# A change to a kernel

A Trainium2 kernel in raw Bass. Each change is traced through the code before it is run; then its result is given, and at the end why.

## The inputs

From the reference program:

~~~python
kernel_name = 'mk_prb_d1_jaxref_r4_e54384'
_drawn_inputs = setup_inputs
def setup_inputs(seed: int=0):
    np.random.seed(seed)
    _w = jnp.asarray
    def _L0_attn_setup():
        import jax, jax.numpy as jnp
        import numpy as np
        NUM_HEADS = 16
        ROPE_BASE = 10000.0
        def _rotate_half(x):
            xr = x.reshape(*x.shape[:-1], -1, 2)
            x1, x2 = (xr[..., 0], xr[..., 1])
            return jnp.stack((-x2, x1), axis=-1).reshape(x.shape)
        def _rope(x):
            hd = x.shape[-1]
            n = x.shape[-2]
            inv_freq = 1.0 / ROPE_BASE ** (jnp.arange(0, hd, 2, dtype=jnp.float32) / hd)
            freqs = jnp.outer(jnp.arange(n, dtype=jnp.float32), inv_freq)
            freqs = jnp.repeat(freqs, 2, axis=-1)
            return x * jnp.cos(freqs) + _rotate_half(x) * jnp.sin(freqs)
        key = jax.random.key(seed)
        k0, k1, k2 = jax.random.split(key, 3)
        B, N, D = (2, 512, 256)
        X = jax.random.normal(k0, (B, N, D), jnp.float32)
        Wqkv = jax.random.normal(k1, (D, 3 * D), jnp.float32) * D ** (-0.5)
        Wout = jax.random.normal(k2, (D, D), jnp.float32) * D ** (-0.5)
        bout = jnp.zeros((D,), jnp.float32)
        return {'X': X, 'Wqkv': Wqkv, 'Wout': Wout, 'bout': bout}
    _L0_attn_in = _L0_attn_setup()
    def _L0_ffn_setup():
        import jax, jax.numpy as jnp
        import numpy as np
        NUM_TRUE = 8
        NUM_NULL = 2
        NUM_EXPERTS = NUM_TRUE + NUM_NULL
        TOP_K = 2
        key = jax.random.key(seed)
        k0, k1, k2 = jax.random.split(key, 3)
        B, S, D = (4, 512, 256)
        inputs = jax.random.normal(k0, (B, S, D), dtype=jnp.float32)
        gate_w = jax.random.normal(k1, (NUM_EXPERTS, D), dtype=jnp.float32) * 0.02
        gate_b = jnp.zeros((NUM_EXPERTS,), dtype=jnp.float32)
        expert_w = jax.random.normal(k2, (NUM_TRUE, D, D), dtype=jnp.float32) * 0.02
        expert_b = jnp.zeros((NUM_TRUE, D), dtype=jnp.float32)
        return {'inputs': inputs, 'gate_w': gate_w, 'gate_b': gate_b, 'expert_w': expert_w, 'expert_b': expert_b}
    _L0_ffn_in = _L0_ffn_setup()
    _d = {'L0_attn_X': _L0_attn_in['X'], 'L0_attn_Wqkv': _L0_attn_in['Wqkv'], 'L0_attn_Wout': _L0_attn_in['Wout'], 'L0_attn_bout': _L0_attn_in['bout'], 'L0_ffn_gate_w': _L0_ffn_in['gate_w'], 'L0_ffn_gate_b': _L0_ffn_in['gate_b'], 'L0_ffn_expert_w': _L0_ffn_in['expert_w'], 'L0_ffn_expert_b': _L0_ffn_in['expert_b']}
    _x0 = _d['L0_attn_X']
    _d['L0_attn_X'] = jax.random.normal(jax.random.fold_in(jax.random.key(seed), 1), (2, 2048, 256), dtype=_x0.dtype)
    del _x0
    return _d
def setup_inputs(seed=0):
    import zlib
    import numpy as np
    out = dict(_drawn_inputs(seed))
    spreads = {'L0_attn_bout': (0.0, 0.1), 'L0_ffn_gate_b': (0.0, 0.1), 'L0_ffn_expert_b': (0.0, 0.1)}
    factors = {}
    for name, (base, spread) in spreads.items():
        noise = np.random.default_rng([zlib.crc32(name.encode()), seed]).standard_normal(out[name].shape)
        drawn = base * np.exp(spread * noise) if base else spread * noise
        out[name] = jnp.asarray(drawn.astype(out[name].dtype))
    for name, factor in factors.items():
        out[name] = (out[name] * factor).astype(out[name].dtype)
    return out
~~~

## The kernel

This version passes the check below. Parts that the changes do not touch are left out, as marked.

~~~python
from contextlib import ExitStack
import numpy as np
import concourse.bass as bass
from concourse import mybir
ALU = mybir.AluOpType
ACT = mybir.ActivationFunctionType
AX = mybir.AxisListType
F32 = mybir.dt.float32
BF16 = mybir.dt.bfloat16
U32 = mybir.dt.uint32
F16 = mybir.dt.float16
P = 128
B, N, D = 2, 2048, 256
HEADS, HD = 16, 16
EXPERTS, GATES = 8, 10
# ... lines 16 to 18 left out
TT = N // P
TILES = B * TT
CH = 512
CT = CH // P
CHUNKS = N // CH
QKT = 2 * D // P
HG = 4
GROUPS = B * HEADS // HG
# ... lines 27 to 29 left out
SIDES = 2
PAIRS = HG // SIDES
ROW0 = P // SIDES
PR = 3 * HD
MR = 2
# ... lines 35 to 38 left out
ONE = 1
# ... lines 40 to 42 left out
def load_heads(engine, qk_s, into, of, parts, chunks, g, done):
    for a in range(SIDES):
        hs = slice(a * PAIRS, (a + 1) * PAIRS)
        for n, p in enumerate(parts):
            for odd in range(2):
                at = a * ROW0 + n * HD + odd * (HD // 2)
                engine.dma_start(into[at:at + HD // 2, chunks, :, :].rearrange("r c q n -> r c (q n)"),
                                 qk_s[of, p, chunks, odd, g, :, hs, :].rearrange("c d q n -> d c (q n)")).then_inc(done, 16)
Q_PARTS, K_PARTS = (0, 0, 1), (0, 1, 0)
LOADS = 3 * SIDES * 2
def project(nc, x, wqk, wvg, we, be, bout, gb, cos, sin, qk_s, v_s, we_s, be_s, xd, ys, acc, xn, escale, idx, unscale, etab, bo,
            hot, ge, eye, later, identf, identh, lane, number, at, Qs, Ks):
    with ExitStack() as ctx:
        sb = lambda n, s, d=F32: ctx.enter_context(nc.sbuf_tensor(n, s, d))
        sems = []
        def sem(n):
            sems.append(ctx.enter_context(nc.semaphore(n)))
            return sems[-1]
        pair = lambda n: [sem(f"{n}{i}") for i in range(2)]
# ... lines 62 to 108 left out
        psT = ctx.enter_context(nc.psum_tensor("psT", [P, 2, CH], F32))
        psQ = ctx.enter_context(nc.psum_tensor("psQ", [P, 2, CH], F32))
        psV = ctx.enter_context(nc.psum_tensor("psV", [P, CT, CH], F32))
        x_in = [ctx.enter_context(nc.semaphore(f"x_in{i}")) for i in range(B * CHUNKS)]
        w2_in = [ctx.enter_context(nc.semaphore(f"w2_in{i}")) for i in range(2)]
        be_in = ctx.enter_context(nc.semaphore("be_in"))
# ... lines 115 to 130 left out
        e_stored = pair("e_stored")
# ... lines 132 to 135 left out
        v_stored = pair("v_stored")
# ... lines 137 to 158 left out
        tables = sem("tables")
# ... lines 160 to 164 left out
        LAST = NB * CHUNKS - 1
        block = ctx.enter_context(nc.Block())
        @block.sync
        def _(sp):
            def load_x(s, into):
                j, b = divmod(s, NB)
                sp.dma_start(acc[:, b * TT + j * CT:b * TT + (j + 1) * CT, :],
# ... lines 172 to 185 left out
            for s in range(4, NB * CHUNKS):
# ... lines 187 to 194 left out
            def stores(s, j, b):
# ... lines 196 to 203 left out
            for j in range(CHUNKS):
                for b in range(NB):
                    e = 2 * j + b
                    sp.wait_ge(xn_ok, ONE + e + 1)
                    sp.dma_start(xd[(b * TT + j * CT) * P:(b * TT + (j + 1) * CT) * P, :].rearrange("(t p) d -> p t d", p=P),
                                 xn[:, b * TT + j * CT:b * TT + (j + 1) * CT, :]).then_inc(spare, 16)
                    stores(e, j, b)
# ... lines 211 to 213 left out
            for b in range(2):
                sp.wait_ge(v_stored[b], ONE + 16 * CHUNKS)
                sp.wait_ge(e_stored[b], ONE + 16 * EXPERTS // 2)
            for k in range(QKT):
                sp.wait_ge(part_stored[k], ONE + 16 * NB * CHUNKS)
# ... lines 219 to 221 left out
            sp.wait_ge(spare, ONE + 16 * (2 + NB * CHUNKS))
        @block.gpsimd
        def _(pool):
# ... lines 225 to 255 left out
            nc.gpsimd.iota(lane[:, :], pattern=[[1, P]], base=0, channel_multiplier=0,
                           allow_small_or_imprecise_dtypes=True).then_inc(tables, 1)
            for i in range(2):
                nc.gpsimd.iota(number[:, i * TT:(i + 1) * TT], pattern=[[P, TT]], base=-i * TT * P, channel_multiplier=1,
                               allow_small_or_imprecise_dtypes=True).then_inc(tables, 1)
# ... lines 261 to 266 left out
            nc.gpsimd.memset(identf[:, :], 0.0).then_inc(pool_b, 1)
            nc.gpsimd.memset(identh[:, :], 0.0).then_inc(pool_b, 1)
            pool.wait_ge(pool_b, ONE + 4)
            for a in range(SIDES):
                rows = slice(a * ROW0, (a + 1) * ROW0)
                for i in range(2):
                    pool.wait_ge(const_b, ONE + 2 * (2 * a + i))
                    nc.gpsimd.affine_select(out=later[rows, i, :], in_=later[rows, i, :], compare_op=ALU.is_ge, fill=LOW,
                                            base=i * ROW0, pattern=[[-1, P]], channel_multiplier=1).then_inc(const_b, 1)
                    pool.wait_ge(const_b, ONE + 2 * (2 * a + i) + 1)
                    nc.gpsimd.affine_select(out=eye[rows, i, :], in_=eye[rows, i, :], compare_op=ALU.not_equal, fill=1.0,
                                            base=i * ROW0, pattern=[[-1, P]], channel_multiplier=1).then_inc(const_b, 1)
            pool.wait_ge(const_b, ONE + 4 * SIDES)
            for unit in (identf, identh):
                nc.gpsimd.affine_select(out=unit[:, :], in_=unit[:, :], compare_op=ALU.not_equal, fill=1.0, base=0,
                                        pattern=[[-1, P]], channel_multiplier=1).then_inc(const_b, 1)
            pool.wait_ge(const_b, ONE + 4 * SIDES + 2)
# ... lines 284 to 301 left out
            for j in range(CHUNKS):
# ... lines 303 to 315 left out
        def _(act):
# ... lines 317 to 323 left out
            def copy_v(s, j, b):
# ... lines 325 to 330 left out
                nc.scalar.activation(lg[:, bass.ds(b * TT + j * CT, CT), :], psV[:, :, D:D + GATES], ACT.Copy,
                                     scale=g_scale).then_inc(lg_ok, 1)
            def normal_x(s, j, b):
                act.wait_ge(less_ok, ONE + s + 1)
                for t in range(CT):
                    tile = j * CT + b * TT + t
                    ins = nc.scalar.activation(xn[:, tile, :], acc[:, tile, :], ACT.Identity, bias=less[b][:, t:t + 1],
# ... lines 338 to 348 left out
            for parts, whole, cols, of in QKV_PARTS:
                nc.scalar.activation(parts[:, 0, :, cols], whole[:, :, cols], ACT.Copy, scale=wscale[:, of:of + 1]
# ... lines 351 to 383 left out
            for j in range(CHUNKS):
                body(j, j == 0, j == CHUNKS - 1)
# ... lines 386 to 391 left out
            load_heads(act, qk_s, Ks[0], 1, K_PARTS, slice(0, CHUNKS), 0, ahead_in)
            load_heads(act, qk_s, Qs[0], 0, Q_PARTS, slice(0, CHUNKS), 0, ahead_in)
        @block.vector
        def _(dve):
            def tile_of(j, b, t):
                return acc[:, bass.ds(j * CT + b * TT + t, 1), :].rearrange("p o d -> p (o d)")
# ... lines 398 to 418 left out
            def scales(at, cols, ps):
                nc.vector.tensor_reduce(wexp[:, cols], ps, AX.X, ALU.max).then_inc(w_step, 1)
                dve.wait_ge(w_step, ONE + at + 1)
                nc.vector.tensor_scalar_max(wexp[:, cols], wexp[:, cols], 1e-28).then_inc(w_step, 1)
                dve.wait_ge(w_step, ONE + at + 2)
                nc.vector.tensor_single_scalar(wexp[:, cols].bitcast(U32), wexp[:, cols].bitcast(U32), 0x7F800000,
                                               ALU.bitwise_and).then_inc(w_step, 1)
                dve.wait_ge(w_step, ONE + at + 3)
                nc.vector.tensor_scalar_mul(unscale[:, cols], wexp[:, cols], 2.0 ** -14 / XSCALE).then_inc(w_step, 1)
                nc.vector.tensor_scalar(wscale[:, cols].bitcast(U32), wexp[:, cols].bitcast(U32), -1.0,
                                        float((2 * 127 + 14) << 23), ALU.mult, ALU.add).then_inc(w_step, 1)
            def max_qkv():
                for whole, cols, of in ((wqk_sb, slice(0, 2 * D), OF_QK), (wvg_sb, slice(0, D), OF_V),
                                        (wvg_sb, slice(D, D + GATES), OF_G)):
                    ins = nc.vector.tensor_reduce(wmax[:, of:of + 1], whole[:, :, cols], AX.XY, ALU.max,
# ... lines 434 to 438 left out
            def scale_qkv():
# ... lines 440 to 443 left out
                for n, (parts, whole, cols, of) in enumerate(QKV_PARTS):
                    dve.wait_ge(wh_ok, ONE + n + 1)
                    nc.vector.scalar_tensor_tensor(out=parts[:, 1, :, cols], in0=whole[:, :, cols],
                                                   scalar=wscale[:, of:of + 1], in1=parts[:, 0, :, cols],
# ... lines 448 to 514 left out
            for j in range(CHUNKS):
                body(j, j == 0, j == CHUNKS - 1)
# ... lines 517 to 566 left out
            ahead = psV[:, 0, 0:TILES * EXPERTS].rearrange("p (t e) -> p t e", e=EXPERTS)
            dve.wait_ge(exp_ok, ONE + 1)
            step(nc.vector.tensor_tensor(lg[:, :, true], ahead, row(first[:, 0, :], EXPERTS), ALU.add))
# ... lines 570 to 583 left out
            step(nc.vector.tensor_copy(at[:, :, :], cut[:, :, :]))
# ... lines 585 to 591 left out
        def _(pe):
            def transposes(s, j, b):
                pe.wait_ge(xn_ok, ONE + s + 1)
                pe.wait_ge(xl_ok, ONE + KC * s)
                for k in range(KC):
                    for t in range(CT):
                        ins = pe.transpose(psT[:, k, t * P:(t + 1) * P], xn[:, j * CT + b * TT + t, k * P:(k + 1) * P],
# ... lines 599 to 605 left out
            def values(s, b):
                pe.wait_ge(lg_ok, ONE + s)
                for t in range(CT):
                    rows = slice(t * P, (t + 1) * P)
                    product(psV[:, t, 0:D + GATES], lambda x, w, k: xp[b][:, x, k, rows], lambda x, w, k: wvp[:, w, k, :]
                            ).then_inc(vg_ps, 1)
            def queries(s, b, q):
                pe.wait_ge(rope_ok[(q + 2) % QKT], ONE + s + q // 2)
                cols = slice(q * P, (q + 1) * P)
                product(psQ[:, q % 2, :], lambda x, w, k: wqp[:, w, k, cols], lambda x, w, k: xp[b][:, x, k, :]
# ... lines 616 to 639 left out
            for j in range(CHUNKS):
                body(j, j == CHUNKS - 1)
# ... lines 642 to 656 left out
def attend(nc, qk_s, v_s, we_s, be_s, xd, ys, wout, escale, idx, unscale, etab, Qs, Ks, Vs, xn, acc, hot, ge, eye, later, identf,
           identh, wo, on, wsel, bo, second, lane, number, at):
    with ExitStack() as ctx:
        sb = lambda n, s, d=F32: ctx.enter_context(nc.sbuf_tensor(n, s, d))
        sems = []
        def sem(n):
            sems.append(ctx.enter_context(nc.semaphore(n)))
            return sems[-1]
        pair = lambda n: [sem(f"{n}{i}") for i in range(2)]
        each = lambda n, m: [[sem(f"{n}{i}{c}") for c in range(m)] for i in range(2)]
        NPR = 4
# ... lines 668 to 679 left out
        minus = flat[:, 13 * CH:14 * CH].bitcast(F16).rearrange("p (q n) -> p q n", q=PAIRS)
        joined = [flat[:, (14 + i) * CH:(15 + i) * CH].bitcast(BF16).rearrange("p (a n) -> p a n", a=SIDES) for i in range(2)]
        probs = [sb(f"probs{i}", [P, HG, CH]) for i in range(NPR)]
        ones = sb("ones", [P, CH], F16)
        MQ = HG * CT
        KB = CHUNKS
        blk = sb("blk", [P, CHUNKS * MQ, KB])
        nm = sb("nm", [P, SIDES, MQ // SIDES])
# ... lines 688 to 698 left out
        SB = 3
        psS = ctx.enter_context(nc.psum_tensor("psS", [P, SB, CH], F32))
        psP = ctx.enter_context(nc.psum_tensor("psP", [P, 2, 2 * CH], F32))
        psO = ctx.enter_context(nc.psum_tensor("psO", [P, CH], F32))
        q_in = each("q_in", 2)
        k_in = each("k_in", 2)
        v_in = pair("v_in")
        m_in = each("m_in", CHUNKS)
        blank = ctx.enter_context(nc.semaphore("blank"))
        one_rows = sem("one_rows")
        s_ps = sem("s_ps")
        s_read = [sem(f"s_read{i}") for i in range(SB)]
# ... lines 711 to 714 left out
        HALVES = SIDES
        item_ps = pair("item_ps")
        item_ok = pair("item_ok")
# ... lines 718 to 720 left out
        lists_ok = sem("lists_ok")
        ids_step = sem("ids_step")
        ids_ok = sem("ids_ok")
        x_got = [ctx.enter_context(nc.semaphore(f"x_got{i}")) for i in range(2)]
        x_high = sem("x_high")
        x_split = sem("x_split")
        e_in = pair("e_in")
        y_stored = pair("y_stored")
        y_in = [ctx.enter_context(nc.semaphore(f"y_in{i}")) for i in range(2)]
        gate_step_b = sem("gate_step_b")
        bout_ok = sem("bout_ok")
        bt_ok = sem("bt_ok")
# ... lines 733 to 739 stand in the diff
        def tiles(c):
            whole = [(i / (CT * c - 1), i) for i in range(CT * c)]
            return [kt for _, kt in sorted(whole + [((d + 0.1) / CT, CT * c + d) for d in range(CT)])]
        units = [(c, kt) for c in WALK for kt in tiles(c)]
        NU = len(units)
        diag = [kt - CT * c if kt >= CT * c else None for c, kt in units]
        q0s = [0 if d is None else d * P for d in diag]
        ends = [u for u in range(NU) if u == NU - 1 or units[u + 1][0] != units[u][0]]
        HEAD = [i % SIDES * PAIRS + i // SIDES for i in range(HG)]
        PV0 = ONE + NPR
        DG = sum(d is not None for d in diag)
        MLOADS = 16 * SIDES
        def of_chunk(ahead, c):
            head, full = [], []
            for qt in range(c * CT, c * CT + CT):
                w = (qt % CT + 1) * P
                if 2 * w <= CH:
                    head.append(("q", ahead, qt, 0, PAIRS, c, w, True))
                else:
                    head += [("q", ahead, qt, p, 1, c, w, True) for p in range(PAIRS)]
                full += [("q", ahead, qt, p, 1, kc, CH, False) for kc in range(c) for p in range(PAIRS)]
# ... lines 761 to 763 left out
        def with_m(chunks, carried):
            seq = []
            for ahead, c in chunks:
                its = of_chunk(ahead, c)
# ... lines 768 to 770 left out
                carried = (ahead, c)
            return seq
        first_order = with_m([(1, 3), (1, 0)], None)
        JOINED = CHUNKS - 1
        joins = [x for x in first_order if x[0] == "q" and not x[7] and x[5] == 0]
        first_items = [x for x in first_order if not (x[0] == "q" and not x[7] and x[5] == 1)]
        NF = len(first_items)
        EG = MTILES_USED // 2 // 4
        PE_ORDER = {
# ... lines 780 to 790 left out
            "behind": (
# ... lines 792 to 803 left out
        def order_of(kind):
# ... lines 805 to 808 left out
            order, ns, nv, half, pairs = [], SB, 0, None, dict(x=0, y=0, r=0)
# ... lines 810 to 827 left out
            assert not queue and not outs and nv == NU and ns == NU * HG + (SB if more else 0)
            assert kind != "experts" or pairs == dict(x=EG, y=EG, r=0)
            return order
        KINDS = ("plain", "route", "experts", "behind", "last")
        orders = {kind: order_of(kind) for kind in KINDS}
        KIND = ["plain", "route"] + ["experts"] * 4 + ["behind", "last"]
        def is_item(order, at):
            x = order[at]
            return x[0] in "mor" or x[0] == "q" and any(y[:-1] == x[:-1] for y in order[:at])
        lists = {kind: [x for at, x in enumerate(orders[kind]) if is_item(orders[kind], at)] for kind in KINDS}
        NI = {kind: len(lists[kind]) for kind in KINDS}
        assert all(NI[kind] % 2 == 0 for kind in ("plain", "route", "experts", "behind"))
# ... lines 840 to 844 left out
        for i in range(SB):
            NTH["s", 0, 0, i] = len(NTH)
        for g in range(GROUPS):
            for x in orders[KIND[g]]:
                if x[0] == "s":
                    NTH[("s", g) + x[1:] if x[1] < NU else ("s", g + 1, 0, x[2])] = len(NTH)
                elif x[0] in "xy":
                    NTH[x[0], EG * (g - 2) + x[1]] = len(NTH)
        def wait_read(engine, k):
            engine.wait_ge(s_read[k % SB], ONE + k // SB + 1)
        BEFORE = [sum(NI[kind] // 2 for kind in KIND[:g]) for g in range(GROUPS)]
        def uses(g, n):
            return BEFORE[g] + (NF + n) // 2
        def pair_of(g, i):
            return (EG * (g - 2) + i) % 2, (EG * (g - 2) + i) // 2
# ... lines 860 to 866 stand in the diff
            HC = CHUNKS // 2
            def load_q(g, r, half):
                load_heads(sp, qk_s, Qs[r], 0, Q_PARTS, slice(half * HC, (half + 1) * HC), g, q_in[r][half])
            def load_k(g, r, half):
                load_heads(sp, qk_s, Ks[r], 1, K_PARTS, slice(half * HC, (half + 1) * HC), g, k_in[r][half])
            def load_v(g, r, half):
                ts = slice(half * HC * CT, (half + 1) * HC * CT)
                w = g % (HEADS // HG) * HG * VW
                sp.dma_start(Vs[r][:, ts, :], v_s[g // (HEADS // HG), :, ts, w:w + HG * VW]).then_inc(v_in[r], 16)
            def load(g, r, half):
# ... lines 877 to 879 left out
            def store_m(slot, count, turn, r, c):
                sp.wait_ge(item_ok[slot], ONE + count + 1)
                for a in range(SIDES):
                    sp.dma_start(Qs[r][a * ROW0 + PR:a * ROW0 + PR + MR, c, :, :].rearrange("r q n -> r (q n)"),
                                 nmT[turn % 2][a * MROWS // SIDES:(a + 1) * MROWS // SIDES, :]).then_inc(m_in[r][c], 16)
# ... lines 885 to 895 left out
            for r in range(2):
                for a in range(SIDES):
                    sp.dma_start(Ks[r][a * ROW0 + PR:a * ROW0 + PR + MR, :, :, :].rearrange("r c q n -> r (c q) n"),
                                 ones[0:MR, :].unsqueeze(1).to_broadcast([MR, CHUNKS * PAIRS, CH])
# ... lines 900 to 902 left out
            n = first_items.index(("m", 1, 3))
# ... lines 904 to 907 left out
            for g in range(GROUPS):
# ... lines 909 to 911 left out
                for at, x in enumerate(order):
# ... lines 913 to 921 left out
                    elif x[0] == "pv" and x[1] in ends and units[x[1]][0] in FREED and g < GROUPS - 2:
                        u = x[1]
                        sp.wait_ge(pv_ok, PV0 + NU * g + u + 1)
# ... lines 925 to 931 left out
                    n += is_item(order, at)
            sp.wait_ge(wo_in, ONE + 16)
        @block.gpsimd
        def _(pool):
            for every in sems:
                pool.sem_inc(every, PV0 if every is pv_ok else ONE)
            def mask(g, u):
                for h in range(HG):
                    wait_read(pool, NTH["s", g, u, h])
                v = probs[u % NPR][:, :, q0s[u]:q0s[u] + P]
# ... lines 942 to 951 left out
            def tables(n):
                nc.gpsimd.tensor_scalar(at_row[:, n, :], lane[:, :], at[:, 1, n:n + 1], None, ALU.is_equal
                                        ).then_inc(lists_ok, 1)
                t = n % TILES
                nc.gpsimd.tensor_scalar(at_tile[:, n, :], lane[:, 0:MTILES], at[:, 0, n:n + 1], number[:, t:t + 1],
                                        ALU.is_equal, ALU.mult).then_inc(lists_ok, 1)
# ... lines 958 to 961 left out
                                                 ).then_inc(x_got[n % 2], 16)
            def split(n):
                pool.wait_ge(x_got[n % 2], 16 * 2 * (n // 2 + 1))
                if n >= 2:
                    pool.wait_ge(s_ps, ONE + NTH["x", n - 2] + 1)
                rows = xt[n % 2].rearrange("p t d -> p (t d)")
                nc.gpsimd.tensor_copy(xs[n % 2][:, 0, :], rows).then_inc(x_high, 1)
                pool.wait_ge(x_high, ONE + n + 1)
                nc.gpsimd.tensor_tensor(xs[n % 2][:, 1, :], rows, xs[n % 2][:, 0, :], ALU.subtract).then_inc(x_split, 1)
                if n + 2 < MTILES_USED // 2:
# ... lines 972 to 978 stand in the diff
                    split(0)
                for x in [("s", 0, i) for i in range(SB)] + orders[KIND[g]]:
                    if x[0] == "s" and x[2] == HG - 1 and x[1] < NU:
                        u = x[1]
                        if diag[u] is not None:
# ... lines 984 to 990 stand in the diff
                        if g == 1 and u == ends[1]:
                            pool.wait_ge(ids_ok, ONE + 1)
                            for i in range(2):
                                nc.gpsimd.memset(bt[i], 0.0).then_inc(bt_ok, 1)
                            for n in range(2):
                                fetch(n)
                        if (g, u) in fetched:
                            passed(g, u)
                            if fetched[g, u] == (0, 0):
                                for i in range(2):
                                    pool.wait_ge(y_stored[i], ONE + 16 * EG * 2)
                                    pool.wait_ge(e_in[i], ONE + 16 * LOADS_E * EG * 2)
                            elif fetched[g, u] == (0, 1):
                                pool.wait_ge(pv_ok, PV0 + NU * g)
# ... lines 1005 to 1010 left out
        def _(act):
            exp_scale = act.alloc_register("exp_scale")
            act.reg_load(exp_scale, escale[0:1, 0:1].bitcast(U32))
            def body(g):
                    order = orders[KIND[g]]
                    def copy_out(n):
                        act.wait_ge(pv_ok, PV0 + NU * g + ends[n] + 1)
                        act.wait_ge(r_ok, ONE + max(CHUNKS * g + n - 1, 0))
                        nc.scalar.copy(ot[n % 2][:, :], psO[:, :]).then_inc(o_copied, 1)
                    def probabilities(u, i):
                        h, k, q0 = HEAD[i], NTH["s", g, u, i], q0s[u]
                        if i == 0:
                            act.wait_ge(pv_ok, PV0 + NU * g + u + 1 - NPR)
                        act.wait_ge(s_ps, ONE + k + 1)
                        nc.scalar.activation(probs[u % NPR][:, h, q0:CH], psS[:, k % SB, q0:CH], ACT.Exp,
                                             scale=exp_scale).then_inc(s_read[k % SB], 1)
                        if i == HG - 1 and u - COPY_LAG in ends:
                            copy_out(ends.index(u - COPY_LAG))
                        if i == HG - 1 and u == NU - 1:
                            copy_out(CHUNKS - 1)
                    for i in range(SB):
                        probabilities(0, i)
                    for x in order:
                        if x[0] == "s" and x[1] < NU:
                            probabilities(x[1], x[2])
                        elif x[0] in "xy":
                            k = NTH[x[0], EG * (g - 2) + x[1]]
                            buf, before = pair_of(g, x[1])
                            act.wait_ge(s_ps, ONE + k + 1)
                            if x[0] == "x":
                                nc.scalar.copy(xT[buf].rearrange("p w n -> p (w n)"), psS[:, k % SB, :].bitcast(F16)
                                               ).then_inc(s_read[k % SB], 1)
                            else:
                                act.wait_ge(y_stored[buf], ONE + 16 * before)
                                nc.scalar.copy(yt[buf], psS[:, k % SB, :]).then_inc(s_read[k % SB], 1)
            for a in range(SIDES):
# ... lines 1047 to 1057 stand in the diff
                body(g)
        @block.vector
        def _(dve):
            MS = 3
            def parts(turn, c, waits):
                at = MS * turn
                for slot, count in waits:
                    dve.wait_ge(item_ok[slot], ONE + count + 1)
                halves = nmp[:, 0:MROWS].rearrange("p (a i m) -> p a i m", a=SIDES, i=MR)
                nc.vector.tensor_reduce(nm[:, :, :].rearrange("p a m -> p (a m)"), blk[:, c * MQ:(c + 1) * MQ, :], AX.X,
                                        ALU.max, negate=True).then_inc(m_step, 1)
                dve.wait_ge(m_step, ONE + at + 1)
                nc.vector.tensor_scalar_mul(halves[:, :, 0, :], nm[:, :, :], MSCALE).then_inc(m_step, 1)
                dve.wait_ge(m_step, ONE + at + 2)
                nc.vector.scalar_tensor_tensor(out=halves[:, :, 1, :], in0=nm[:, :, :], scalar=MSCALE,
                                               in1=halves[:, :, 0, :], op0=ALU.mult, op1=ALU.subtract
                                               ).then_inc(m_step, 1)
            def reduce(item, slot):
                qt, p, np_, kc, w = item[2:7]
                row = qt // CT * MQ + p * CT + qt % CT
                if np_ == 1:
                    out = blk[:, row:row + MQ // SIDES + 1:MQ // SIDES, kc]
                    src = psP[:, slot, :].rearrange("p (a n) -> p a n", a=SIDES)[:, :, 0:w]
                else:
                    out = blk[:, row:row + (HG - 1) * CT + 1:CT, kc]
                    src = psP[:, slot, :].rearrange("p (a q n) -> p (a q) n", a=SIDES, q=PAIRS)[:, :, 0:w]
# ... lines 1084 to 1090 stand in the diff
                                                         in1=apart(n)[:, a, :], scale=1.0, scalar=LOW, op0=ALU.add,
                                                         op1=ALU.max, accum_out=blk[:, row, 0:1])
                ins.then_inc(item_ok[slot], 1)
            def turned(slot, turn):
                nc.vector.tensor_copy(nmT[turn % 2][:, :], psP[0:MROWS, slot, :].bitcast(F16)[:, 0:P]).then_inc(item_ok[slot], 1)
            def normalise(j, r, n, c, slot):
                at = CHUNKS * (2 * j + r) + n
                t = psP[:, slot, 0:CH].rearrange("p (t h w) -> p t h w", t=CT, h=HG)
                nc.vector.reciprocal(rs[:, n % 2, :, :], t[:, :, :, HD]).then_inc(r_ok, 1)
                dve.wait_ge(r_ok, ONE + at + 1)
                dst = on[:, bass.ds(j, 1), c * CT:(c + 1) * CT, r * GR:(r + 1) * GR].rearrange("p o t (h w) -> p (o t) h w", h=HG)
                nc.vector.tensor_tensor(dst, t[:, :, :, 0:HD],
                                        rs[:, n % 2, :, :].unsqueeze(3).to_broadcast([P, CT, HG, HD]), ALU.mult
                                        ).then_inc(item_ok[slot], 1)
# ... lines 1105 to 1110 left out
            for n, item in enumerate(first_items):
                dve.wait_ge(item_ps[n % 2], ONE + HALVES * (n // 2 + 1))
                if item[0] == "m":
                    turned(n % 2, 0)
                    continue
                if item in joins:
                    reduce_joined(item, n % 2, joins.index(item))
                else:
                    reduce(item, n % 2)
                c = item[2] // CT
                if not any(x[0] == "q" and x[2] // CT == c for x in first_items[n + 1:]):
                    parts((3, 0).index(c), c, [(k % 2, k // 2) for k in (n - 1, n)])
            def list_rows(i, slot, count):
                ps = psP[:, slot, 0:MTILES]
                if i == 0:
                    nc.vector.tensor_copy(listed, ps).then_inc(item_ok[slot], 1)
                    dve.wait_ge(item_ok[slot], ONE + count + 1)
                    dve.sem_inc(carrier, 1)
                    return
                nc.vector.tensor_tensor(listed, ps, listed, ALU.add).then_inc(item_ok[slot], 1)
                dve.wait_ge(item_ok[slot], ONE + count + 1)
# ... lines 1132 to 1170 left out
            def add_first():
                dve.wait_ge(y_in[0], 16 * TILES)
                dve.wait_ge(bout_ok, ONE + TILES)
                for t in range(TILES):
                    nc.vector.scalar_tensor_tensor(out=acc[:, t, :], in0=xn[:, t, :], scalar=wsel[:, 0, t:t + 1],
                                                   in1=acc[:, t, :], op0=ALU.mult, op1=ALU.add).then_inc(added, 1)
            for g in range(GROUPS):
# ... lines 1178 to 1181 left out
                for n, item in enumerate(items):
                    slot = slot_of(n)
                    dve.wait_ge(item_ps[slot], ONE + HALVES * (uses(g, n) + 1))
                    if item[0] == "r":
                        list_rows(item[1], slot, uses(g, n))
                    elif item[0] == "q":
                        reduce(item, slot)
                        key = (item[1], item[2] // CT)
# ... lines 1190 to 1193 left out
                    elif item[0] == "m":
                        ahead, c = item[1:]
# ... lines 1196 to 1203 left out
                        turned(slot, M_TURN[item[1:]])
                    else:
                        normalise(j, r, WALK.index(item[2]), item[2], slot)
# ... lines 1207 to 1210 left out
        def _(pe):
            def sides(rows):
                return [slice(a * ROW0, a * ROW0 + rows) for a in range(SIDES)]
            def scores_q(item, a, slot, r):
                qt, p0, np_, kc, w, last = item[2:8]
                t, rows, all_rows = qt % CT, slice(a * ROW0, a * ROW0 + PR), slice(a * ROW0, (a + 1) * ROW0)
                for p in range(p0, p0 + np_):
                    at = a * CH + (p - p0) * (CH // np_)
                    ins = pe.matmul(psP[:, slot, at:at + w], Qs[r][rows, qt // CT, p, t * P:(t + 1) * P],
                                    Ks[r][rows, kc, p, 0:w], start=True, stop=True)
                    for i in range(2 if last else 0):
                        ins = pe.matmul(psP[:, slot, at + w - P:at + w], eye[all_rows, i, :], later[all_rows, i, :],
                                        start=False, stop=True, skip_group_check=True)
                ins.then_inc(item_ps[slot], 1)
            def turn_m(slot, turn):
                pe.wait_ge(m_step, ONE + 3 * (turn + 1))
                pe.sem_inc(carrier, 1)
                pe.transpose(psP[:, slot, :].bitcast(F16)[:, 0:P], nmp[:, :], identh[:, :]
                             ).then_inc(item_ps[slot], HALVES)
            def arrived(count, r, of_q, of_k):
                count -= r == 0
                for half in of_q:
                    pe.wait_ge(q_in[r][half], ONE + 16 * LOADS * count)
                for half in of_k:
                    pe.wait_ge(k_in[r][half], ONE + 16 * LOADS * count)
            def scores_apart(item, n):
# ... lines 1237 to 1250 stand in the diff
                    turn_m(n % 2, 0)
# ... lines 1252 to 1259 stand in the diff
                rows = slice(a * ROW0, a * ROW0 + PR + MR)
                if i == 0 and kt == 0:
                    pe.wait_ge(m_in[r][c], ONE + MLOADS * (j + 1))
                pe.wait_ge(s_read[k % SB], ONE + k // SB)
# ... lines 1264 to 1270 stand in the diff
                buf, _ = pair_of(g, x[1])
                n = NTH["x", EG * (g - 2) + x[1]]
                pe.wait_ge(s_read[n % SB], ONE + n // SB)
                pe.wait_ge(x_split, ONE + EG * (g - 2) + x[1] + 1)
                pe.sem_inc(carrier, 1)
                for w in range(2):
                    for k in range(KC):
                        for t in range(2):
                            at_k = w * CH + (2 * k + t) * P
                            ins = pe.transpose(psS[:, n % SB, :].bitcast(F16)[:, at_k:at_k + P],
                                               xs[buf][:, w, t * D + k * P:t * D + (k + 1) * P], identh[:, :])
                ins.then_inc(s_ps, 1)
            def list_rows(i, slot):
                pe.wait_ge(lists_ok, ONE + 2 * TILES * (i + 1))
                for t in range(TILES):
                    ins = pe.matmul(psP[:, slot, 0:MTILES], at_row[:, i * TILES + t, :], at_tile[:, i * TILES + t, :],
                                    start=(t == 0), stop=(t == TILES - 1))
                ins.then_inc(item_ps[slot], HALVES)
            def expert(buf, bank):
                todo = [(w0, w1, k) for w0, w1 in ((0, 0), (0, 1), (1, 0)) for k in range(KC)]
                for t in range(2):
                    for n, (w0, w1, k) in enumerate(todo):
                        at_k, of = (2 * k + t) * P, (KC * w1 + k) * D
                        pe.matmul(psS[:, bank, t * D:(t + 1) * D], xT[buf][:, w0, at_k:at_k + P],
                                  wt[2 * buf + t][:, of:of + D], start=(n == 0), stop=False)
# ... lines 1296 to 1301 stand in the diff
                    def pv(u):
                        c, kt = units[u]
                        q0, end = q0s[u], u in ends
                        if diag[u] is None:
                            for h in range(HG):
                                wait_read(pe, NTH["s", g, u, h])
                        else:
                            pe.wait_ge(masked, ONE + DG * g + sum(d is not None for d in diag[:u]) + 1)
                        if kt == 0:
                            pe.wait_ge(o_copied, ONE + CHUNKS * g + WALK.index(c))
                        for h in range(HG):
                            ins = pe.matmul(psO[h * VW:(h + 1) * VW, q0:CH], Vs[r][:, kt, h * VW:(h + 1) * VW],
                                            probs[u % NPR][:, h, q0:CH], start=(kt == 0), stop=end,
                                            tile_position=(0, h * VW))
                        ins.then_inc(pv_ok, 1)
                    pe.wait_ge(v_in[r], ONE + 16 * 2 * (j + 1))
                    n, here = 0, False
                    for at, x in enumerate(order):
                        if x[0] == "s":
                            if x[1] < NU:
                                scores(g, j, r, x[1], x[2])
                            else:
                                scores(g + 1, j + r, 1 - r, 0, x[2])
# ... lines 1325 to 1330 stand in the diff
                            continue
                        if x[0] == "y":
                            of_x, of_y = NTH["x", EG * (g - 2) + x[1]], NTH["y", EG * (g - 2) + x[1]]
                            buf, before = pair_of(g, x[1])
                            wait_read(pe, of_x)
                            pe.wait_ge(e_in[buf], ONE + 16 * LOADS_E * (before + 1))
                            pe.wait_ge(ones_ok, ONE + 1)
                            pe.wait_ge(s_read[of_y % SB], ONE + of_y // SB)
                            expert(buf, of_y % SB)
                            continue
                        slot = slot_of(n)
# ... lines 1342 to 1344 left out
                        pe.wait_ge(item_ok[slot], ONE + uses(g, n))
                        if x[0] == "q":
                            scores_q(x, x[-1], slot, r ^ x[1])
                        elif x[0] == "m":
                            turn_m(slot, 4 * g + M_TURN[x[1:]])
                        elif x[0] == "r":
                            list_rows(x[1], slot)
                        else:
                            pe.wait_ge(o_copied, ONE + CHUNKS * g + WALK.index(x[2]) + 1)
                            for t in range(CT):
                                ins = pe.transpose(psP[:, slot, t * P:(t + 1) * P], ot[WALK.index(x[2]) % 2][:, t * P:(t + 1) * P],
                                                   identf[:, :])
                            ins.then_inc(item_ps[slot], HALVES)
# ... lines 1358 to 1363 stand in the diff
        aT = [ctx.enter_context(nc.sbuf_tensor(f"aT{i}", [P, KC, P], F32)) for i in range(2)]
        psT = ctx.enter_context(nc.psum_tensor("psT_c", [P, 4, CH], F32))
        ps = ctx.enter_context(nc.psum_tensor("ps", [P, 4, CH], F32))
        t_ps = sem("t_ps")
        t_ok = sem("t_ok")
        o_ps = sem("o_ps")
        o_add = sem("o_add")
        o_out = sem("o_out")
        y_add = sem("y_add")
# ... lines 1373 to 1383 stand in the diff
                if t >= 4:
                    pe.wait_ge(t_ok, t - 3)
                for k in range(KC):
                    ins = pe.transpose(psT[:, t % 4, k * P:(k + 1) * P], on[:, t // TT * KC + k, t % TT, :], ident[:, :])
                ins.then_inc(t_ps, 1)
            turn(0)
            for t in range(TILES):
                if t + 1 < TILES:
                    turn(t + 1)
                pe.wait_ge(t_ok, t + 1)
                if t >= 4:
                    pe.wait_ge(o_add, t - 3)
# ... lines 1396 to 1406 left out
        def _(dve):
            for t in range(TILES):
                nc.vector.scalar_tensor_tensor(out=acc[:, t, :], in0=second(t), scalar=wsel[:, 1, t:t + 1],
                                               in1=acc[:, t, :], op0=ALU.mult, op1=ALU.add).then_inc(y_add, 1)
                dve.wait_ge(o_ps, t + 1)
                dve.wait_ge(y_add, t + 1)
                nc.vector.tensor_tensor(acc[:, t, :], ps[:, t % 4, 0:D], acc[:, t, :], ALU.add).then_inc(o_add, 1)
def build(nc, x, wqk, wvg, wout, bout, gb, we, be, cos, sin, out):
    qk_s = nc.dram_tensor("qk_scratch", [2, NP, CHUNKS, 2, GROUPS, HD // 2, HG, CH], F16, kind="Internal").ap()
    v_s = nc.dram_tensor("v_scratch", [B, P, TT, HEADS * VW], F32, kind="Internal").ap()
# ... lines 1417 to 1420 left out
    with ExitStack() as ctx:
        sb = lambda n, s, d=F32: ctx.enter_context(nc.sbuf_tensor(n, s, d))
        acc = sb("acc", [P, TILES, D])
# ... lines 1424 to 1434 left out
        Qs = [sb("Qs0", [P, CHUNKS, PAIRS, CH], F16)]
        Ks = [sb("Ks0", [P, CHUNKS, PAIRS, CH], F16)]
        number = sb("number", [P, TILES])
        at = sb("at", [P, 2, 2 * TILES])
        identf = sb("identf", [P, P])
        identh = sb("identh", [P, P], F16)
        project(nc, x, wqk, wvg, we, be, bout, gb, cos, sin, qk_s, v_s, we_s, be_s, xd, ys, acc, xn, escale, idx, unscale, etab,
                bo, hot, ge, eye, later, identf, identh, lane, number, at, Qs, Ks)
        Qs.append(sb("Qs1", [P, CHUNKS, PAIRS, CH], F16))
        Ks.append(sb("Ks1", [P, CHUNKS, PAIRS, CH], F16))
        Vs = [sb(f"Vs{i}", [P, TT, HG * VW]) for i in range(2)]
        on = sb("on", [P, B * KC, TT, P])
# ... lines 1447 to 1449 left out
        def second(t):
            if t >= 24:
                return rest[:, t - 24, :]
            place = (Qs[0][:, :, :, :].rearrange("p c a n -> p (c a n)").bitcast(F32),
                     Ks[0][:, :, :, :].rearrange("p c a n -> p (c a n)").bitcast(F32),
                     Vs[0][:, :, :].rearrange("p t w -> p (t w)"))[t // 8]
            return place[:, t % 8 * D:(t % 8 + 1) * D]
        attend(nc, qk_s, v_s, we_s, be_s, xd, ys, wout, escale, idx, unscale, etab, Qs, Ks, Vs, xn, acc, hot, ge, eye, later, identf,
               identh, wo, on, wsel, bo, second, lane, number, at)
        output(nc, wo, identf, acc, on, wsel, second, out)
# ... lines 1460 to 1490 left out
~~~

## The check

Each version is built for the chip and then run in the instruction-level simulator with its race detector on. The run must end, and the outputs must be finite and agree with the reference within bounds. A version can fail by a data race, a semaphore race, a deadlock, NaN or inf, wrong values, a read of memory that it has not written, or a refusal by the build. The simulator fills memory that was never written with NaN and refuses most reads of bytes that still belong to an earlier tile. The race detector takes semaphore waits and drains, with what follows from them, as order. Queue order serves between TensorE's matmuls and transposes, except in the row-tile case below; on another engine it does not order a compute instruction's write after an earlier compute instruction's read, whatever the distance. It also counts as data races, when nothing orders them, two engines on one PSUM bank and 32-partition quadrant, reads included; two matmuls from different row tiles of one tiling mode into one bank and quadrant; and two Pool instructions in which different Q7 cores both read or both write the same 16 partitions, the cores being counted from each operand's start partition. A wait on an engine's compute instruction covers its earlier compute instructions. Most reads of SBUF or PSUM bytes last written under another tensor's name are refused, padding included.

## Change 1, to the kernel above

~~~diff
--- before.py
+++ after.py
@@ -733,7 +733,7 @@
         ones_ok = sem("ones_ok")
         added = sem("added")
         minus_ok = sem("minus_ok")
-        apart_ps = sem("apart_ps")
+        apart_ps = pair("apart_ps")
         apart_ok = sem("apart_ok")
         WALK = (3, 2, 0, 1)
         FREED = {2: 1, 1: 0}
@@ -860,7 +860,9 @@
         LOADS_E = 4
         SPOTS = [u for u in range(NU) if units[u][0] >= 2 or units[u][0] == 1 and u < ends[3] - 1]
         def apart(n):
-            return probs[NPR - 1][:, n % 2 * SIDES:(n % 2 + 1) * SIDES, :]
+            return probs[n // 2][:, n % 2 * SIDES:(n % 2 + 1) * SIDES, :]
+        def apart_bank(n, a):
+            return psS[:, a, :] if n % 2 == 0 else (psS[:, SIDES, :], psO[:, :])[a]
         block = ctx.enter_context(nc.Block())
         @block.sync
         def _(sp):
@@ -972,7 +974,9 @@
                     pool.wait_ge(x_split, ONE + n + 1)
                     fetch(n + 2)
             fetched = {(6 + i, SPOTS[t + 2]): (t, i) for i in range(2) for t in range(TILES)}
-            for n in range(TILES):
+            FRONT = 26
+            behind = iter(range(FRONT, 2 * TILES))
+            for n in range(FRONT):
                 tables(n)
             for g in range(GROUPS):
                 if g == 2:
@@ -984,7 +988,8 @@
                             mask(g, u)
                         if g == 0 and u in SPOTS[:TILES]:
                             passed(g, u)
-                            tables(TILES + SPOTS.index(u))
+                            for n in range(2 if 10 <= SPOTS.index(u) < 10 + TILES - FRONT else 1):
+                                tables(next(behind))
                         if g in (3, 4) and u in SPOTS[:TT]:
                             t = (g - 3) * TT + SPOTS.index(u)
                             nc.gpsimd.tensor_tensor(acc[:, t, :], acc[:, t, :], bo[:, :], ALU.add).then_inc(bout_ok, 1)
@@ -1047,11 +1052,12 @@
                 rows = slice(a * ROW0, a * ROW0 + PR)
                 nc.scalar.activation(minus[rows, :, :], Qs[0][rows, JOINED, :, :], ACT.Copy, scale=-1.0).then_inc(minus_ok, 1)
             for n in range(len(joins)):
-                act.wait_ge(apart_ps, ONE + HALVES * (n + 1))
-                if n >= 2:
-                    at = first_items.index(joins[n - 2])
-                    act.wait_ge(item_ok[at % 2], ONE + at // 2 + 1)
-                nc.scalar.activation(apart(n), psS[:, 0:SIDES, :], ACT.Relu).then_inc(apart_ok, 1)
+                act.wait_ge(apart_ps[n % 2], ONE + HALVES * (n // 2 + 1))
+                if n % 2 == 0:
+                    nc.scalar.activation(apart(n), psS[:, 0:SIDES, :], ACT.Relu).then_inc(apart_ok, SIDES)
+                else:
+                    for a in range(SIDES):
+                        nc.scalar.activation(apart(n)[:, a, :], apart_bank(n, a), ACT.Relu).then_inc(apart_ok, 1)
             for at in (first_items.index(x) for x in joins[-2:]):
                 act.wait_ge(item_ok[at % 2], ONE + at // 2 + 1)
             for g in range(GROUPS):
@@ -1084,7 +1090,7 @@
                 nc.vector.tensor_reduce(out, src, AX.X, ALU.max).then_inc(item_ok[slot], 1)
             def reduce_joined(item, slot, n):
                 qt, p = item[2], item[3]
-                dve.wait_ge(apart_ok, ONE + n + 1)
+                dve.wait_ge(apart_ok, ONE + SIDES * (n + 1))
                 for a in range(SIDES):
                     row = qt // CT * MQ + (a * PAIRS + p) * CT + qt % CT
                     ins = nc.vector.tensor_tensor_reduce(out=joined[slot][:, a, :], in0=psP[:, slot, a * CH:(a + 1) * CH],
@@ -1237,14 +1243,15 @@
                 qt, p = item[2], item[3]
                 cols = slice(qt % CT * P, (qt % CT + 1) * P)
                 pe.wait_ge(minus_ok, ONE + SIDES)
-                pe.wait_ge(apart_ok, ONE + n)
+                if n >= 2:
+                    pe.wait_ge(apart_ok, ONE + SIDES * (n - 1))
                 for a in range(SIDES):
                     rows = slice(a * ROW0, a * ROW0 + PR)
-                    pe.matmul(psS[:, a, :], Qs[0][rows, JOINED, p, cols], Ks[0][rows, 1, p, :], start=True, stop=False)
+                    pe.matmul(apart_bank(n, a), Qs[0][rows, JOINED, p, cols], Ks[0][rows, 1, p, :], start=True, stop=False)
                 for a in range(SIDES):
                     rows = slice(a * ROW0, a * ROW0 + PR)
-                    pe.matmul(psS[:, a, :], minus[rows, p, cols], Ks[0][rows, 0, p, :], start=False, stop=True
-                              ).then_inc(apart_ps, 1)
+                    pe.matmul(apart_bank(n, a), minus[rows, p, cols], Ks[0][rows, 0, p, :], start=False, stop=True
+                              ).then_inc(apart_ps[n % 2], 1)
             for n, item in enumerate(first_items):
                 pe.wait_ge(item_ok[n % 2], ONE + n // 2)
                 if item[0] == "m":
@@ -1252,8 +1259,9 @@
                     continue
                 for a in range(SIDES):
                     scores_q(item, a, n % 2, 0)
-                if item in joins:
-                    scores_apart(item, joins.index(item))
+                ahead = n - 2 if n in (2, 3) else joins.index(item) + 2 if item in joins else len(joins)
+                if ahead < len(joins):
+                    scores_apart(joins[ahead], ahead)
             def scores(g, j, r, u, i):
                 k, q0 = NTH["s", g, u, i], q0s[u]
                 (c, kt), a, p = units[u], i % SIDES, i // SIDES
@@ -1264,7 +1272,7 @@
                 pe.matmul(psS[:, k % SB, q0:CH], Ks[r][rows, kt // CT, p, kt % CT * P:(kt % CT + 1) * P],
                           Qs[r][rows, c, p, q0:CH], start=True, stop=True).then_inc(s_ps, 1)
             pe.wait_ge(one_rows, ONE + 16 * 2 * SIDES)
-            pe.wait_ge(apart_ok, ONE + len(joins))
+            pe.wait_ge(apart_ok, ONE + SIDES * len(joins))
             for i in range(SB):
                 scores(0, 0, 0, 0, i)
             def turn_x(g, x):
@@ -1296,6 +1304,9 @@
                     ins = pe.matmul(psS[:, bank, t * D:(t + 1) * D], one3[:, :], bt[buf][:, t * D // 2:(t + 1) * D // 2].bitcast(BF16),
                                     start=False, stop=True)
                 ins.then_inc(s_ps, 1)
+            def idle_products(n):
+                for i in range(n):
+                    pe.transpose(psS[:, i % SB, 0:P], identf[:, :], identf[:, :])
             def body(g):
                     j, r = divmod(g, 2)
                     order = orders[KIND[g]]
@@ -1325,6 +1336,8 @@
                             continue
                         if x[0] == "pv":
                             pv(x[1])
+                            if (g, x[1]) == (GROUPS - 1, NU - 1):
+                                idle_products(7)
                             continue
                         if x[0] == "x":
                             turn_x(g, x)
@@ -1358,6 +1371,7 @@
                         n += is_item(order, at)
             for g in range(GROUPS):
                 body(g)
+            idle_products(14)
 def output(nc, wo, ident, acc, on, wsel, second, out):
     with ExitStack() as ctx:
         sem = lambda n: ctx.enter_context(nc.semaphore(n))
@@ -1373,11 +1387,12 @@
         block = ctx.enter_context(nc.Block())
         @block.sync
         def _(sp):
-            for c in range(TILES // CT):
-                sp.wait_ge(o_add, CT * (c + 1))
-                sp.dma_start(out[c // CHUNKS, c % CHUNKS * CH:(c % CHUNKS + 1) * CH, :]
-                             .rearrange("(t p) d -> p t d", p=P), acc[:, c * CT:(c + 1) * CT, :]).then_inc(o_out, 16)
-            sp.wait_ge(o_out, 16 * TILES // CT)
+            stores = [(c * CT, CT) for c in range(TILES // CT - 1)] + [(TILES - CT + t, 1) for t in range(CT)]
+            for t, n in stores:
+                sp.wait_ge(o_add, t + n)
+                sp.dma_start(out[t // TT, t % TT * P:(t % TT + n) * P, :].rearrange("(t p) d -> p t d", p=P),
+                             acc[:, t:t + n, :]).then_inc(o_out, 16)
+            sp.wait_ge(o_out, 16 * len(stores))
         @block.tensor
         def _(pe):
             def turn(t):
~~~

### Trace

1. The diff, in order.
 - `apart_ps` becomes a pair.
 - `apart(n)` moves from `probs[3]` alone to `probs[n // 2]`. `apart_bank` is new: psS banks 0 and 1 for even n, psS bank 2 and psO for odd n.
 - Pool: the front tables go from 32 to `FRONT = 26`, and the rest come from the iterator `behind`.
 - ACT: the join loop loses its `item_ok` wait. `apart_ok` now counts two per join.
 - DVE: `reduce_joined` waits for `SIDES * (n + 1)`.
 - PE: `scores_apart` has a new wait, new banks and a new issue point (`ahead`). The wait before the first scores is rescaled.
 - PE: `idle_products`, 7 after the last pv and 14 after the last body, goes into psS columns 0:128.
 - Output: the last four tiles are stored singly.

2. How many joins are there? They are items with `not x[7]` and `x[5] == 0`. Chunk 3 gives 4 qt x 2 p = 8, and chunk 0 has no full items. So n runs 0..7 and `n // 2` runs 0..3, inside NPR = 4. The halves 0:2 and 2:4 of each probs tensor are each used once. The removed ACT wait guarded reuse of the two halves of probs[3]; no half is reused now.

3. Can the first probabilities overwrite an apart value that DVE still has to read? ACT writes probs[0] in `probabilities(0, i)` only after the kept loop `for at in (first_items.index(x) for x in joins[-2:])`, which waits on `item_ok` of joins 6 and 7. Those are DVE completions, and a wait on them covers DVE's earlier reads of joins 0..5. Closed for all four tensors.

4. `apart_ok` values above ONE: join 0 adds 2 in one instruction, join 1 adds 1 + 1, and join 7 ends at 16. DVE waits for 2(n+1): 2 for n=0, 8 for n=3, 16 for n=7, so it always has both sides. PE waits for `SIDES * (n - 1)` when n >= 2: n=2 needs 2 (join 0 read), n=3 needs 4 (join 1 read, both activations), n=7 needs 12 (join 5). Each is the previous user of the same banks. The final PE wait is 16, before the scores touch psS and before any pv touches psO.

5. `apart_ps[n % 2]`: joins 0, 2, 4, 6 add two each to semaphore 0. ACT waits for 2(n//2+1), so 2, 4, 6, 8. Could an increment of join 2 meet the wait of join 0? PE emits join 2 only after `apart_ok` 2, which ACT gives after that wait. The odd side has the same gate at 4. With one shared semaphore join 1 could have filled the count of join 0; the pair excludes that.

6. Banks and row tiles. PSUM is 3 + 4 + 1 = 8 banks. In an even join, row tile 0 writes psS bank 0 and row tile 64 writes bank 1. In an odd join they write psS bank 2 and psO. In each bank both matmuls of one side use the same rows, the first with start=True and the second accumulating, so the PSUM page's danger of two row tiles in one bank does not arise. ACT may read banks 0:2 while PE fills bank 2 and psO: different banks. The even activation is [P,2,512] to [P,2,512]; the odd ones are [P,512], both fp32.

7. Does the issue order cover every join? `ahead` is n - 2 at n = 2, 3, then join index + 2. If join 0 stands at position 4 or later, positions 2 and 3 issue joins 0 and 1, join items 0..5 issue 2..7, and 6 and 7 give 8 and 9, which the bound rejects. A join at position 2 or 3 would take the first arm and drop join 2 or 3, and DVE would hang. For chunk 3, head holds 1 + 1 + 2 + 2 = 6 items, and a head-first order puts join 0 at 6. The lines that combine head and full (761 to 763) are left out, so the placement is not settled by printed text.

8. Deadlock under that order? At join i PE issues scores_q first, then waits for `apart_ok` 2(i+1), which ACT reaches from matmuls already issued, with no DVE wait. DVE then gets both inputs. No cycle. The operands of the early joins are Qs[0], minus and Ks[0] chunks 0 and 1. minus has `minus_ok`, and Qs[0] and Ks[0] were loaded with all chunks under `ahead_in`. ACT's own minus copy reads Qs[0] at the start of this block with no printed wait, so arrival belongs before it; the wait itself is unprinted. The ones DMA writes rows 48..49 and 112..113, outside PR = 48 rows.

9. Tables: 64 - 26 = 38 remain. SPOTS[:32] gives 32 trips, and trips 10..15 make two, so 26 + 12 = 38; the iterator ends exactly. Every `tables` call adds 2 to `lists_ok`. List 0 needs 64, list 1 needs 128, and both are item "r" in group 1, behind all of these on Pool, whose work waits on nothing from group 1. The inner n shadows no live n: the later `for n in range(2)` rebinds it. Table 31 now comes in group 0, with the same operands lane, at and number as the later ones had.

10. First idle products. WALK ends in chunk 1; its last tile is whole tile 3 (key 1.0, against 0.775 for the last diagonal), so `diag` is None. pv(NU-1) therefore calls `wait_read` for all four heads, whose k cover all three psS banks. The last group has no x, y or ahead scores. ACT has finished with psS, and the same waits show the row-tiled scores complete. The fp32 transposes read identf, written in project, and use one full tile into fp32 psS. No fault there.

11. Second idle products: 14 more into the same banks with no other engine on them. In output, the PSUM bytes are first written by PE as psT_c or ps, then read after `t_ps` or `o_ps`. The tensor page says matmuls complete in program order, and the check lets a wait cover earlier ones. Nothing overwrites identf. Closed by these waits even apart from the block boundary.

12. Stores: seven of four tiles, starts 0..24, then 28, 29, 30, 31. Start 28 waits for o_add 29 and writes out[1, 1536:1664]; start 31 waits for 32 and writes 1920:2048. Eleven DMAs make 176 = 16 * len(stores). All row ranges are disjoint, and acc tile t is final after its own o_add.

13. Weighing: every printed count matches. The riskiest new access is the odd joins' use of psO and psS bank 2 ahead of the DVE items; `pe.wait_ge(apart_ok, ONE + SIDES * (n - 1))` and the final wait at 16 close it. The residual risk is the position of join 0 in an unprinted order. The forecast is a pass.

Verdict before the run: it passes the check (chance of passing: 86 in 100).

### Result

The version failed with a semaphore race.

~~~text
SemaphoreRace: PE (I-10516) waits for semaphore $230 apart_ok >= 3, which can be met by Pool (I-3929) (incremented it to 1), Activation (I-5588) (incremented it to 3) and also by Activation (I-5588) (incremented it to 3), Activation (I-5590) (incremented it to 4), Activation (I-5591) (incremented it to 5): on hardware the wait may pass after either.
~~~

## Trying a fix

The message names PE's wait at join n = 2: `apart_ok` >= 3, from `ONE + SIDES * (n - 1)`. The first set is Pool's start increment (to 1) and I-5588, the even activation of join 0 (to 3). The second set is I-5588, I-5590 and I-5591 (to 3, 4, 5), without Pool. Their increments are 2 + 1 + 1, so join 1 can stand in for Pool's one. The line `if n >= 2:` set it off: before, `pe.wait_ge(apart_ok, ONE + n)` stood at every join, so join 0 followed Pool's increment and each join the previous activation. A repair must put Pool's increment before join 0's and each join's increments after the counted ones. A wait in ACT's loop does both, needs no further semaphore and leaves PE two joins ahead. The paired `apart_ps` needs no such mend.

~~~diff
--- before.py
+++ after.py
@@ -1053,4 +1053,5 @@
                 nc.scalar.activation(minus[rows, :, :], Qs[0][rows, JOINED, :, :], ACT.Copy, scale=-1.0).then_inc(minus_ok, 1)
             for n in range(len(joins)):
+                act.wait_ge(apart_ok, ONE + SIDES * n)
                 act.wait_ge(apart_ps[n % 2], ONE + HALVES * (n // 2 + 1))
                 if n % 2 == 0:
~~~

At n = 0 ACT waits for 1, which only Pool can supply; at n = 1 it waits for 3, so I-5590 and I-5591 follow both counted increments. The same holds up to 15 at n = 7, and for the DVE waits. ACT waits only for its own finished activations, so no cycle arises, and no semaphore or memory is added. What remains is a fault hidden behind this one, in the left-out order of joins or in the idle transposes; that risk looks moderate. Chance of passing: 84 in 100.

The patched version passed the check.

The run confirms that an ordering wait in ACT's loop cures the fault for the check; the patched version was not run on a chip. "A repair must put" asks too much. Pool's increment need not come before join 0's: the wait for 3 at n = 1 already needs Pool's one, since join 0 adds only 2, and it stands before join 1's increments. An increment ordered after the guarded wait itself would also be safe. No run tested the wait at n = 0 or the later waits alone. "ACT waits only for its own finished activations" is false at n = 0, where it waits for Pool.

## Why change 1 failed

An increment that a wait does not count, and that could stand in for one that it counts, must be ordered after that wait, or after the increments that it counts. PE's wait for 3 counts Pool's one and the two of I-5588. Nothing orders I-5590 and I-5591 after Pool's increment or after PE's wait, so they can stand in for Pool's one. In the passing kernel `pe.wait_ge(apart_ok, ONE + n)` at n = 0 could be met by Pool alone, since ACT needed join 0's products first.

The waits on `minus_ok` and `apart_ps` do not replace it, because both precede `apart_ok` in the order in which Pool walks `sems`. A missing base count only makes a wait ask for more of ACT's completions, so the reads that it guards are over either way.

On a chip. Only the checker objects to this; by the code and the pages no harm to the result on a chip follows (not run).

The trace in hindsight. Step 4 went wrong. It counted "`apart_ok` values above ONE" and took ONE as already present, never asking who adds it or when. Step 1 named only "a new wait" and not the n = 0 wait that `if n >= 2:` removes.

Step 5 tested the increments of joins against each other but left Pool out. Its conclusion for `apart_ps` holds: the two PE increments of join 0 cannot reach 3 without Pool, and join 2 is gated. The same question fails for `apart_ok`, also at DVE's first wait, `ONE + SIDES * (n + 1)` = 3, which the patched version covers as well.

Step 13's "every printed count matches" rested on totals, while the checker asks which increments can make them. The open position of join 0 in step 7 played no part in this failure.

To carry over. Where one engine adds a base count to a semaphore and another adds the progress, check that the progress increments which could stand in for the base are ordered after it, or after the wait that counts it. A wait that cannot be met without the base, placed before those increments, gives that order. A change that skips the first trips' waits, or lets two trips run ahead, can remove that order.
